# A change to a kernel

A Trainium2 kernel in raw Bass. Each change is traced through the code before it is run; then its result is given, and at the end why.

## The inputs

From the reference program:

~~~python
kernel_name = 'mk_lm_tower_d1_tok_ids1024_r4_139ce8'
~~~

The reference program's inputs, by name, type and shape:

~~~text
x: int32 [32, 128]
L0_tok_weight: float32 [16384, 64]
L0_tok_proj: float32 [64, 256]
L0_attn_ln_w: float32 [256]
L0_attn_ln_b: float32 [256]
L0_attn_wq: float32 [16, 256, 16]
L0_attn_wk: float32 [16, 256, 16]
L0_attn_wv: float32 [16, 256, 16]
L0_attn_wo: float32 [256, 256]
L0_ffn_router_w: float32 [8, 256]
L0_ffn_gate_w: float32 [8, 704, 256]
L0_ffn_up_w: float32 [8, 704, 256]
L0_ffn_down_w: float32 [8, 256, 704]
~~~

## The kernel

This version passes the check below. Parts that the changes do not touch are left out, as marked.

~~~python
from contextlib import ExitStack
import concourse.bass as bass
from concourse import mybir
F32 = mybir.dt.float32
BF16 = mybir.dt.bfloat16
F16 = mybir.dt.float16
I32 = mybir.dt.int32
U32 = mybir.dt.uint32
ALU = mybir.AluOpType
ACT = mybir.ActivationFunctionType
AX = mybir.AxisListType.X
P = 128
SEQS, SEQ = 32, 128
BUCKETS, RANK = 16384, 64
D, KC = 256, 2
HEADS, HD = 16, 16
EXPERTS, INNER = 8, 704
HALF = INNER // 2
# ... lines 19 to 21 left out
QUARTERS, QH = 4, 4
# ... lines 23 to 30 left out
FIRST_K = 4
RN = 96
PAIRS = 2 * SEQS
TILES = (2 * SEQS * SEQ + EXPERTS * (P - 1)) // P
# ... lines 35 to 37 left out
SCALE = HD ** -0.5
ROWS = 2 * HD
ZN = RANK + 1
# ... lines 41 to 47 left out
def wait(eng, sem, value):
    if isinstance(value, int) and value <= 0:
        return
    eng.wait_ge(sem, value)
def waits_apart(eng, met, *waits):
    waits = [(sem, value) for sem, value in waits if not isinstance(value, int) or value > 0]
    waits = [(sem, value if isinstance(value, int) else eng.to_reg(value)) for sem, value in waits]
    eng.wait_ge(*met)
    for sem, value in waits:
        eng.wait_ge(sem, value)
def build(nc, tokens, emb, proj, ln_w, ln_b, wq, wk, wv, wo, router, gate_up, down, out):
    xs = nc.dram_tensor("normed_tokens", (TOKENS, XW), F32).ap()
    ctx = ExitStack()
    with ctx:
        def sb(name, shape, dt=F32):
            return ctx.enter_context(nc.sbuf_tensor(name, shape, dt))
        def sem(name):
            return ctx.enter_context(nc.semaphore(name))
        bank = [ctx.enter_context(nc.psum_tensor(f"bank{n}", [P, 512], F32)) for n in range(8)]
        ident = sb("ident", [P, P])
        identb = sb("identb", [P, P], BF16)
        identh = sb("identh", [P, P], F16)
# ... lines 70 to 76 stand in the diff
        iota_tile = sb("iota_tile", [P, TILES])
        trash_row = sb("trash_row", [P, 1])
        iota_pair = sb("iota_pair", [P, PAIRS])
        place1 = sb("place1", [P, 1])
        iota_expert = sb("iota_expert", [P, EXPERTS])
        ln_mul = sb("ln_mul", [P, 2])
        ln_add = sb("ln_add", [P, 2])
        minus_half = sb("minus_half", [P, 2])
        proj_s = sb("proj_s", [P, D])
        wo_s = sb("wo_s", [P, KC, D])
# ... lines 87 to 101 left out
        centred = scaled[0:RANK, 3 * D:4 * D]
        centred_t = scaled[:, 4 * D:4 * D + KC * ZN].rearrange("p (c n) -> p c n", c=KC)
        row_mean = scaled[0:RANK, 5 * D:5 * D + 2]
        unit_max = sb("unit_max", [P, 2, 4])
        part_max = sb("part_max", [P, 2])
        exponent_i = sb("exponent_i", [P, 2], I32)
        exponent = sb("exponent", [P, 2])
        weight_scale = sb("weight_scale", [P, 2])
        exponents = sb("exponents", [P, EXPERTS, 2])
# ... lines 111 to 117 stand in the diff
        REGION = 8192
        region = sb("region", [P, REGION])
        used = [0]
        def part(*shape, dt=F32):
            n = 1
            for s in shape:
                n *= s
            words = n if dt not in (BF16, F16) else n // 2
            a = region[:, used[0]:used[0] + words]
# ... lines 127 to 142 left out
        v_half = part(2, HEADS * ROWS)
        spare = used[0]
        probs = part(QUARTERS, QH * P)
        probs_t = part(QUARTERS, QH * P)
        attn_t = part(KC, P)
        wqk_s = region[:, spare:spare + KC * 2 * D].rearrange("p (c n) -> p c n", c=KC)
        wv_s = region[:, spare + KC * 2 * D:spare + KC * 3 * D].rearrange("p (c n) -> p c n", c=KC)
        x2 = sb("x2", [P, 2, D])
# ... lines 151 to 158 left out
        minus_max = part(QUARTERS, QH)
        bnF, mvF, aF, rF, nmF = part(6), part(2), part(2), part(2), part(2)
        bnO, mvO, aO, rO, nmO = part(6), part(2), part(2), part(2), part(2)
# ... lines 162 to 188 left out
        first = sb("first", [P, TILES])
# ... lines 190 to 208 left out
        ld_tok, ld_att, ld_exp = sem("ld_tok"), sem("ld_att"), sem("ld_exp")
        const_v, const_p, const_q = sem("const_v"), sem("const_p"), sem("const_q")
        hashed = sem("hashed")
        p_sum, p_mean, p_mid, p_turned, p_scaled, fold_ps, fold_sb, both_e = (
            sem(n) for n in ("p_sum", "p_mean", "p_mid", "p_turned", "p_scaled", "fold_ps", "fold_sb", "both_e"))
        idx_ready = sem("idx_ready")
        emb_in = [sem("emb_in0"), sem("emb_in1")]
        embT_ps, embT_sb, h_ps = sem("embT_ps"), sem("embT_sb"), sem("h_ps")
        f_bn, f_mv, f_a, f_pow, f_nm, f_r1, z_sb, sum_sb, base_sb = (
            sem(n) for n in ("f_bn", "f_mv", "f_a", "f_pow", "f_nm", "f_r1", "z_sb", "sum_sb", "base_sb"))
        zT_ps, yT_sb, qk_ps, k_sb, q_sb, v_ps, v_sb = (
# ... lines 220 to 227 stand in the diff
        x2T_ps, x2T_sb, lg_ps = sem("x2T_ps"), sem("x2T_sb"), sem("lg_ps")
        c_max, c_idx, c_sub, c_exp, c_rec, c_w = (
            sem(n) for n in ("c_max", "c_idx", "c_sub", "c_exp", "c_rec", "c_w"))
        part_sb, max_part, e_int, e_diag, e_all, e_max, e_sb, scale_sb, e_put = (
            sem(n) for n in ("part_sb", "max_part", "e_int", "e_diag", "e_all", "e_max", "e_sb", "scale_sb", "e_put"))
        scaled_sb, w_hi, w_lo = sem("scaled_sb"), sem("w_hi"), sem("w_lo")
        x_hi, x_lo = sem("x_hi"), sem("x_lo")
        h_clear, hi_sb = sem("h_clear"), sem("hi_sb")
        hid_out = [sem("hid_out0"), sem("hid_out1")]
        zero_sb, zero_out = sem("zero_sb"), sem("zero_out")
        route, rank_ps = sem("route"), sem("rank_ps")
        oh_lo, oh_hi, oh_hp, oh_hc, tab_mm = (
            sem(n) for n in ("oh_lo", "oh_hi", "oh_hp", "oh_hc", "tab_mm"))
        m_sb, both_sb, counted = sem("m_sb"), sem("both_sb"), sem("counted")
        tile_sb, tok_sb, row_sb, gain_sb = sem("exp_of_sb"), sem("tok_sb"), sem("row_sb"), sem("gain_sb")
        tidx, ridx = sem("tidx"), sem("ridx")
        xe_in = [sem("xe_in0"), sem("xe_in1")]
        xeT_ps, xeT_sb = sem("xeT_ps"), sem("xeT_sb")
        gu_ps, silu_sb, hid2_sb, hT_ps, hT_sb, y_ps, y_sb = (
            sem(n) for n in ("gu_ps", "silu_sb", "hid2_sb", "hT_ps", "hT_sb", "y_ps", "y_sb"))
        w_half, w_slot = sem("w_half"), sem("w_slot")
        y_out = sem("y_out")
        block = ctx.enter_context(nc.Block())
# ... lines 251 to 258 stand in the diff
        LAST_I = FIRST_I + 2 * EXPERTS
        def unit_of(i, since):
            n = i - since
            return At(n // 2, n % 2) if 0 <= n < 2 * EXPERTS else None
        def run_sequences(step, eng):
            def straight(first, last):
                for i in range(first, last):
                    step(*(sequence(i + d) for d in (3, 2, 1, 0, -1, -2)), *(unit_of(i, FIRST_I + n) for n in (0, 2, 3)))
            def loop(first, last, units):
                with eng.Fori(first // 2, last // 2) as k:
                    for u in range(2):
                        measured = At(k - FIRST_K, u) if units else None
                        split = At(k - FIRST_K - 1, u) if units else None
                        step(*(At(k, u).plus(d) for d in (3, 2, 1, 0, -1, -2)), measured, split, split and split.plus(-1))
# ... lines 273 to 292 left out
        def _(eng):
# ... lines 294 to 305 left out
            def store(at):
                eng.wait_ge(hid_sb, at.i + 1)
                eng.dma_start(out[bass.ds(at.i * SEQ, SEQ), :], hidden[:, at.u, :]).then_inc(hid_out[at.u], 16)
                eng.wait_ge(x_lo, at.i + 1)
# ... lines 310 to 325 left out
        def _(eng):
            eng.memset(ident[:, :], 0.0).then_inc(const_p, 1)
# ... lines 328 to 336 left out
            eng.affine_select(out=ident[:, :], in_=ident[:, :], compare_op=ALU.not_equal, fill=1.0, base=0,
                              pattern=[[-1, P]], channel_multiplier=1).then_inc(const_q, 1)
            eng.affine_select(out=causal[:, :], in_=causal[:, :], compare_op=ALU.is_ge, fill=NEG, base=0,
                              pattern=[[0, QH], [-1, P]], channel_multiplier=1).then_inc(const_q, 1)
            eng.affine_select(out=before[:, :], in_=before[:, :], compare_op=ALU.is_gt, fill=0.0, base=0,
                              pattern=[[1, P]], channel_multiplier=-1).then_inc(const_q, 1)
            eng.affine_select(out=headmask[:, :], in_=headmask[:, :], compare_op=ALU.is_ge, fill=0.0, base=0,
                              pattern=[[-HD, 8]], channel_multiplier=1).then_inc(const_q, 1)
            eng.wait_ge(const_q, 4)
            eng.affine_select(out=headmask[:, :], in_=headmask[:, :], compare_op=ALU.is_ge, fill=0.0, base=HD - 1,
                              pattern=[[HD, 8]], channel_multiplier=-1).then_inc(const_q, 1)
# ... lines 348 to 362 left out
            def step(ahead, early, front, mid, back, chosen, measured, split, halved):
                if mid is not None:
                    waits_apart(eng, (hashed, 5), (sum_sb, mid.i + 1), (hid_sb, mid.i - 1))
# ... lines 366 to 370 left out
                if chosen is not None:
                    waits_apart(eng, (hashed, 5), (x2_sb, chosen.i + 1), (x2_out[chosen.u], 16 * chosen.k))
                    eng.tensor_copy(x_parts[:, chosen.u, 0:D], x2[:, chosen.u, :]).then_inc(x_hi, 1)
                    waits_apart(eng, (hashed, 5), (x_hi, chosen.i + 1))
                    eng.tensor_tensor(x_parts[:, chosen.u, D:2 * D], x2[:, chosen.u, :], x_parts[:, chosen.u, 0:D],
                                      ALU.subtract).then_inc(x_lo, 1)
                if halved is not None:
                    second_weights(halved, 1)
                if chosen is not None:
                    waits_apart(eng, (hashed, 5), (m_sb, chosen.i + 1))
                    eng.tensor_tensor(both_h[:, chosen.i, :], chosen_mask[:, chosen.i, 0, :], chosen_mask[:, chosen.i, 1, :],
                                      ALU.add).then_inc(both_sb, 1)
                    waits_apart(eng, (hashed, 5), (both_sb, chosen.i + 1), (counted, chosen.i))
                    eng.tensor_tensor(cum_h[:, chosen.i + 1, :], cum_h[:, chosen.i, :], both_h[:, chosen.i, :],
                                      ALU.add).then_inc(counted, 1)
                if halved is not None:
                    second_weights(halved, 2)
                if early is not None:
                    eng.wait_ge(emb_in[early.u], 32 * (early.k + 1))
                    wait(eng, z_sb, early.i - 1)
                    eng.tensor_tensor(both_emb[:, early.u, :], pair_emb[:, early.u, 0:RANK], pair_emb[:, early.u, RANK:2 * RANK],
                                      ALU.add).then_inc(both_e, 1)
                    eng.wait_ge(f_a, early.i + 1)
                    eng.tensor_tensor(rF[:, :], aF[:, :], minus_half[:, :], ALU.pow).then_inc(f_pow, 1)
                if back is not None:
                    eng.wait_ge(o_a, back.i + 1)
                    eng.tensor_tensor(rO[:, 0:1], aO[:, 0:1], minus_half[:, 0:1], ALU.pow).then_inc(o_pow, 1)
            run_sequences(step, eng)
            def weigh(g, u):
# ... lines 400 to 402 left out
                eng.tensor_tensor(hv[:, :, 1, :], hi,
                                  iota_pair[:, bass.ds(g * GROUP, GROUP)].unsqueeze(2).to_broadcast([P, GROUP, TILES]),
                                  ALU.mult).then_inc(oh_hc, 1)
# ... lines 406 to 422 left out
            def scatter(at):
# ... lines 424 to 427 left out
                eng.indirect_dma_start(
                    out=out, out_offset=bass.IndirectOffsetOnAxis(ap=row_idx[:, at.u:at.u + 1], axis=0),
                    in_=y_s[:, at.u, :], in_offset=None, compute_op=ALU.add,
# ... lines 431 to 444 left out
        def _(eng):
            eng.wait_ge(const_q, 5)
            eng.wait_ge(const_v, N_CONST)
            eng.wait_ge(ld_att, N_ATT)
            for c in range(KC):
                eng.wait_ge(p_mid, 1)
                mm = eng.transpose(VB[:, c * RANK:(c + 1) * RANK], centred[:, c * P:(c + 1) * P], ident[0:RANK, 0:RANK])
            mm.then_inc(p_turned, 1)
            eng.wait_ge(p_scaled, 2 * KC)
            for c in range(KC):
                mm = eng.matmul(FB[0:ZN, :], centred_t[:, c, :], wqk_s[:, c, :], start=(c == 0), stop=(c == KC - 1))
            mm.then_inc(fold_ps, 1)
            for c in range(KC):
                mm = eng.matmul(OB[0:ZN, 0:D], centred_t[:, c, :], wv_s[:, c, :], start=(c == 0), stop=(c == KC - 1))
            mm.then_inc(fold_ps, 1)
            eng.wait_ge(fold_sb, 3)
            def scores(at, two):
                if two == 0:
                    eng.wait_ge(k_sb, at.i + 1)
                wait(eng, exp_sb, 2 * at.i + two)
                wait(eng, dif_sb, 2 * at.i + two)
                for q in (2 * two, 2 * two + 1):
                    eng.matmul(S[q % 2][:, :], identb[:, :], causal[:, :], start=True, stop=False, skip_group_check=True)
                for m in range(KC):
                    for q in (2 * two, 2 * two + 1):
                        group = slice(q * ROWS, (q + 1) * ROWS)
                        mm = eng.matmul(S[q % 2][:, m * 2 * P:(m + 1) * 2 * P], q_t[group, at.u, m, :],
                                        k_masked[group, at.u, m * 2 * P:(m + 1) * 2 * P], start=False, stop=(m == KC - 1),
                                        skip_group_check=True)
                        if m == KC - 1:
                            mm.then_inc(s_ps, 1)
            def probs_turn(at, q):
                eng.wait_ge(dif_sb if q % 2 else exp_sb, 2 * at.i + q // 2 + 1)
                wait(eng, pT_sb, 4 * at.i + q - 1)
                for h in range(QH):
                    mm = eng.transpose(PT[q % 2][:, h * P:(h + 1) * P], probs[:, q, h * P:(h + 1) * P], ident[:, :])
                mm.then_inc(pT_ps, 1)
            def weigh_values(at, two):
                eng.wait_ge(pT_sb, 4 * at.i + 2 * two + 2)
                if two == 0:
                    eng.wait_ge(v_sb, at.i + 1)
                    wait(eng, attn_sb, at.i)
                for col in (0, D):
# ... lines 488 to 497 stand in the diff
                    mm = eng.transpose(dst[:, c * P:(c + 1) * P], src[:, c * P:(c + 1) * P], ident[:, :])
                mm.then_inc(done, 1)
            def step(ahead, early, front, mid, back, chosen, measured, split, halved):
                if mid is not None:
                    scores(mid, 0)
                if back is not None:
                    probs_turn(back, 2)
                    probs_turn(back, 3)
                if front is not None:
# ... lines 507 to 510 left out
                    eng.transpose(FB[0:ZN, 0:P], z[:, 0:ZN], ident[:, :]).then_inc(zT_ps, 1)
                if chosen is not None:
                    eng.wait_ge(x2_sb, chosen.i + 1)
                    wait(eng, c_idx, chosen.i)
                    turn(OB, x2[:, chosen.u, :], x2T_ps)
                if front is not None:
                    eng.wait_ge(yT_sb, front.i + 1)
                    for m in range(4):
                        mm = eng.matmul(FB[:, m * P:(m + 1) * P], zqk_s[:, m * P:(m + 1) * P], y_t[0:ZN, :],
                                        start=True, stop=True)
                    mm.then_inc(qk_ps, 1)
                if chosen is not None:
                    eng.wait_ge(x2T_sb, chosen.i + 1)
# ... lines 524 to 541 stand in the diff
                    wait(eng, k_sb, early.i)
                    eng.transpose(FB[:, 0:P], pair_emb[:, early.u, :], ident[:, :]).then_inc(embT_ps, 1)
                if mid is not None:
                    probs_turn(mid, 0)
                    probs_turn(mid, 1)
                if early is not None:
                    eng.wait_ge(embT_sb, early.i + 1)
                    wait(eng, v_sb, early.i)
# ... lines 550 to 558 stand in the diff
                if mid is not None:
                    weigh_values(mid, 0)
            run_sequences(step, eng)
            eng.wait_ge(counted, SEQS)
            bh = both_h[:, :, :].rearrange("p a b -> p (a b)")
            eng.matmul(bank[0][:, 0:NE], before[:, :], bh, start=True, stop=False)
            eng.matmul(bank[0][:, 0:NE], onesb[:, :], cum_h[:, 0:SEQS, :].rearrange("p a b -> p (a b)"), start=False, stop=True).then_inc(rank_ps, 1)
            eng.matmul(bank[1][:, 0:EXPERTS], onesb[:, :], cum_h[:, SEQS, :], start=True, stop=True).then_inc(rank_ps, 1)
            def fill(k, u, first=False, last=False):
                g = 2 * k + u
# ... lines 569 to 571 left out
                for c in range(GROUP):
                    mm = eng.matmul(bank[2][:, 0:2 * TILES], onehot_lo[:, u, c * P:(c + 1) * P],
                                    onehot_hv[:, u, c * 2 * TILES:(c + 1) * 2 * TILES],
                                    start=(first and c == 0), stop=(last and c == GROUP - 1))
                mm.then_inc(tab_mm, 1)
# ... lines 577 to 587 left out
            def tokens_turn(at):
                eng.wait_ge(xe_in[at.u], 16 * (at.k + 1))
                wait(eng, xeT_sb, at.i)
                for c in range(2 * KC):
                    mm = eng.transpose(turned_x[:, c * P:(c + 1) * P], xe_parts[:, at.u, c * P:(c + 1) * P], identh[:, :])
                mm.then_inc(xeT_ps, 1)
            def widen(at, e, half):
# ... lines 595 to 597 left out
                for g in range(2):
                    for c in range(KC):
                        for x_part, w_part in ((0, 0), (0, 1), (1, 0)):
                            mm = eng.matmul(bank[2 * half + g][:, 0:HALF],
# ... lines 602 to 605 left out
                mm.then_inc(gu_ps, 1)
            def inner_turn(at, half):
# ... lines 608 to 610 left out
                for c, w in enumerate(CHUNKS):
                    mm = eng.transpose(bank[4 + half][0:w, c * P:(c + 1) * P], h_s[:, half, c * P:c * P + w], ident[:, :])
                mm.then_inc(hT_ps, 1)
            def narrow(at, e):
                eng.wait_ge(hT_sb, 2 * at.i + 2)
                wait(eng, y_sb, at.i)
                for half in range(2):
                    for c, w in enumerate(CHUNKS):
                        for h_part, w_part in ((h_hi, 0), (h_hi, 1), (h_lo, 0)):
                            mm = eng.matmul(bank[6][:, 0:D], h_part[0:w, half, c * P:(c + 1) * P],
# ... lines 621 to 623 left out
                mm.then_inc(y_ps, 1)
# ... lines 625 to 641 left out
        def _(eng):
            eng.wait_ge(ld_att, N_ATT)
            def exps(at, q):
                n = 2 * at.i + q // 2
                eng.wait_ge(max_even, n + 1)
                for h in range(QH):
                    act = eng.activation(probs[:, q, h * P:(h + 1) * P], S[q % 2][:, h * P:(h + 1) * P], ACT.Exp,
                                         bias=minus_max[:, q, h:h + 1])
                act.then_inc(exp_sb, 1)
            for c in range(KC):
                eng.copy(centred_t[:, c, RANK:ZN], lnb_s[:, c:c + 1]).then_inc(p_scaled, 1)
            eng.wait_ge(p_turned, 1)
            for c in range(KC):
                eng.activation(centred_t[:, c, 0:RANK], VB[:, c * RANK:(c + 1) * RANK], ACT.Identity,
                               scale=lnw_s[:, c:c + 1]).then_inc(p_scaled, 1)
            eng.wait_ge(fold_ps, 1)
            for kind in range(2):
                eng.copy(zqk_s[:, kind * D:(kind + 1) * D].rearrange("p (m q n) -> p m q n", m=KC, q=QUARTERS),
                         FB[0:ZN, kind * D:(kind + 1) * D].rearrange("p (q m n) -> p m q n", q=QUARTERS, m=KC)).then_inc(fold_sb, 1)
            eng.wait_ge(fold_ps, 2)
            eng.copy(zv_s[:, :], OB[0:ZN, 0:D]).then_inc(fold_sb, 1)
            def scale_unit(at, j):
# ... lines 664 to 666 left out
                unit = (gu_s[:, at.k, at.u, 0, :], gu_s[:, at.k, at.u, 1, :], down_s[:, at.k, at.u, :])[j]
                eng.activation(whole, unit, ACT.Identity, scale=weight_scale[:, kind:kind + 1]).then_inc(scaled_sb, 1)
            def first_part(at, j):
                waits_apart(eng, (hashed, 5), (scaled_sb, 3 * at.i + j + 1))
                whole, hi, _ = weight_units(at)[j]
                eng.copy(hi, whole).then_inc(w_hi, 1)
            def probs_move(at, q):
                n = 4 * at.i + q
                eng.wait_ge(pT_ps, n + 1)
# ... lines 676 to 681 stand in the diff
                    eng.wait_ge(zT_ps, front.i + 1)
                    wait(eng, v_ps, front.i)
                    eng.copy(y_t[0:ZN, :], FB[0:ZN, 0:P]).then_inc(yT_sb, 1)
                if back is not None:
                    probs_move(back, 3)
                if chosen is not None:
                    eng.wait_ge(x2T_ps, chosen.i + 1)
                    wait(eng, lg_ps, chosen.i)
                    eng.copy(x2_t.rearrange("p a b -> p (a b)"), OB[:, 0:D]).then_inc(x2T_sb, 1)
                if front is not None:
                    eng.wait_ge(f_r1, front.i + 1)
                    wait(eng, base_sb, front.i)
                    eng.activation(new_base[:, :], VB[:, D:2 * D], ACT.Identity, bias=nmF[:, 0:1],
                                   scale=aF[:, 0:1]).then_inc(sum_sb, 1)
                if mid is not None:
                    exps(mid, 0)
                if front is not None:
                    eng.wait_ge(qk_ps, front.i + 1)
                    wait(eng, s_ps, 4 * front.i - 4)
# ... lines 701 to 710 stand in the diff
                    eng.copy(v_half[:, front.u, :].rearrange("p (g x e) -> p g x e", x=4, e=HD)[:, :, 0:4:3, :],
                             VB[:, 0:D].rearrange("p (g b e) -> p g b e", b=2, e=HD)).then_inc(v_sb, 1)
                if chosen is not None:
                    eng.wait_ge(c_sub, chosen.i + 1)
                    eng.activation(sorted_x, sorted_x, ACT.Exp, scale=1 / X_SCALE, accum_out=exp_sum).then_inc(c_exp, 1)
                if split is not None:
                    scale_unit(split, 0)
                if early is not None:
                    eng.wait_ge(embT_ps, early.i + 1)
# ... lines 720 to 723 left out
                if split is not None:
                    scale_unit(split, 1)
# ... lines 726 to 728 left out
                if split is not None:
                    first_part(split, 0)
                    scale_unit(split, 2)
                    first_part(split, 1)
                    first_part(split, 2)
            run_sequences(step, eng)
            def weigh(g, u):
# ... lines 736 to 738 left out
                eng.activation(hv[:, :, 0, :], hi, ACT.Identity, scale=place1[:, 0:1]).then_inc(oh_hp, 1)
# ... lines 740 to 744 left out
            def turned(at):
                eng.wait_ge(xeT_ps, at.i + 1)
                wait(eng, gu_ps, 2 * at.i - 2)
                eng.copy(xe_t[:, at.u, :], turned_x[:, 0:2 * KC * P]).then_inc(xeT_sb, 1)
            turned(tile_at(0))
            def step(prev, at, nxt, after):
                if at is None:
                    return
                for half in range(2):
                    n = 2 * at.i + half
                    waits_apart(eng, (gain_sb, 2), (gu_ps, n + 1), (hid2_sb, n - 1))
                    eng.activation(silu[:, half, :], bank[2 * half][:, 0:HALF], ACT.Silu,
                                   scale=gate_gain[:, bass.ds(at.i, 1)]).then_inc(silu_sb, 1)
                if nxt is not None:
                    turned(nxt)
                for half in range(2):
# ... lines 761 to 763 left out
                    eng.copy(h_hi[:, half, :], bank[4 + half][:, 0:3 * P]).then_inc(hi_sb, 1)
            run_tiles(step, eng)
        @block.vector
        def _(eng):
            eng.memset(scaled[:, 0:D], 0.0).then_inc(zero_sb, 1)
            eng.memset(onesb[:, :], 1.0).then_inc(const_v, 1)
# ... lines 770 to 772 left out
            eng.tensor_scalar(hash_s[:, :, 0], tok_s[:, :], 31.0, 7.0, ALU.mult, ALU.add).then_inc(hashed, 1)
            eng.tensor_scalar(hash_s[:, :, 1], tok_s[:, :], 131.0, 13.0, ALU.mult, ALU.add).then_inc(hashed, 1)
# ... lines 775 to 777 left out
            eng.memset(cum_h[:, 0, :], 0.0).then_inc(const_v, 1)
            eng.memset(ln_mul[:, 0:1], 1.0).then_inc(const_v, 1)
            eng.memset(ln_mul[:, 1:2], 1.0 + EPS).then_inc(const_v, 1)
            eng.memset(ln_add[:, 0:1], EPS).then_inc(const_v, 1)
            eng.memset(ln_add[:, 1:2], EPS * EPS).then_inc(const_v, 1)
            eng.wait_ge(const_p, 9)
            eng.tensor_scalar(trash_row[:, :], count_place, float(TOKENS - 1), None,
                              ALU.add).then_inc(const_v, 1)
            eng.tensor_copy(iota_tile[:, :], row_of[:, :]).then_inc(const_v, 1)
            eng.tensor_copy(iota_lo[:, :], count_lo).then_inc(const_v, 1)
            eng.tensor_copy(place1[:, :], count_place).then_inc(const_v, 1)
            eng.tensor_copy(iota_expert[:, :], count_expert).then_inc(const_v, 1)
            eng.wait_ge(const_q, 1)
            eng.tensor_copy(identb[:, :], ident[:, :]).then_inc(const_v, 1)
# ... lines 792 to 802 stand in the diff
            eng.wait_ge(ld_att, N_ATT)
            eng.tensor_reduce(row_mean[:, 0:1], proj_s[0:RANK, :], AX, ALU.add).then_inc(p_sum, 1)
            eng.wait_ge(p_sum, 1)
            eng.tensor_scalar(row_mean[:, 1:2], row_mean[:, 0:1], -1.0 / D, None, ALU.mult).then_inc(p_mean, 1)
            eng.wait_ge(p_mean, 1)
            eng.tensor_scalar(centred[:, :], proj_s[0:RANK, :], row_mean[:, 1:2], 0.5, ALU.add, ALU.mult).then_inc(p_mid, 1)
            def row_max(at, q):
                n = 2 * at.i + q // 2
                eng.wait_ge(s_ps, 4 * at.i + q + 1)
                if q % 2 == 0:
                    wait(eng, exp_sb, n - 1)
                eng.tensor_reduce(minus_max[:, q, :], S[q % 2][:, :].rearrange("p (h t) -> p h t", h=QH), AX,
                                  ALU.max, negate=True).then_inc(max_odd if q % 2 else max_even, 1)
            def differences(at, q):
# ... lines 817 to 819 left out
                eng.tensor_tensor(probs[:, q, :].rearrange("p (h t) -> p h t", h=QH),
                                  S[q % 2][:, :].rearrange("p (h t) -> p h t", h=QH),
                                  minus_max[:, q, :].unsqueeze(2).to_broadcast([P, QH, P]), ALU.add).then_inc(dif_sb, 1)
# ... lines 823 to 834 left out
            def exponents_of(at):
# ... lines 836 to 840 left out
                eng.tensor_tensor(exponent_diag, identb[:, :].unsqueeze(1).to_broadcast([P, 2, P]),
                                  exponent_i[:, :].unsqueeze(2).to_broadcast([P, 2, P]), ALU.mult).then_inc(e_diag, 1)
            def scale_of(at):
                eng.wait_ge(e_all, at.k + 1)
                wait(eng, e_put, at.k)
                eng.tensor_reduce(exponent[:, :], OB[:, 0:D].rearrange("p (v t) -> p v t", v=2), AX,
                                  ALU.max).then_inc(e_max, 1)
                eng.wait_ge(e_max, at.k + 1)
                eng.tensor_scalar(exponent[:, :], exponent[:, :], float(LEAST), None, ALU.max).then_inc(e_sb, 1)
                eng.wait_ge(e_sb, at.k + 1)
                wait(eng, scaled_sb, 6 * at.k)
                eng.tensor_scalar(weight_scale[:, :].bitcast(I32), exponent[:, :], -ONE_EXPONENT,
                                  (2 * BIAS - 1 + TOP) * ONE_EXPONENT, ALU.mult, ALU.add).then_inc(scale_sb, 1)
                eng.tensor_copy(exponents[:, at.k, :], exponent[:, :]).then_inc(e_put, 1)
            def keys(front):
                eng.wait_ge(q_sb, front.i + 1)
                wait(eng, s_ps, 4 * front.i - 4)
                eng.tensor_tensor(k_masked[:, front.u, :].rearrange("p (m a t) -> p m a t", m=KC, a=2),
                                  FB[:, 2 * P:4 * P].rearrange("p (m t) -> p m t", m=KC).unsqueeze(2).to_broadcast([P, KC, 2, P]),
                                  parity[:, :].unsqueeze(1).unsqueeze(3).to_broadcast([P, KC, 2, P]), ALU.mult).then_inc(k_sb, 1)
            h = VB[:, D:2 * D]
            logit = OB[:, D:D + EXPERTS]
            def step(ahead, early, front, mid, back, chosen, measured, split, halved):
                if front is not None:
                    eng.wait_ge(f_pow, front.i + 1)
                    wait(eng, sum_sb, front.i)
                    eng.tensor_scalar(nmF[:, 0:1], rF[:, 0:1], mvF[:, 0:1], -1.0, ALU.mult, ALU.mult).then_inc(f_nm, 1)
                    eng.wait_ge(both_e, front.i + 1)
                    wait(eng, zT_ps, front.i)
                    eng.tensor_scalar(z[:, 0:RANK], both_emb[:, front.u, :], rF[:, 1:2], None, ALU.mult).then_inc(z_sb, 1)
                    eng.wait_ge(f_nm, front.i + 1)
                    eng.tensor_scalar(aF[:, 0:1], rF[:, 0:1], 1.0, None, ALU.add).then_inc(f_r1, 1)
# ... lines 873 to 883 stand in the diff
                    differences(mid, 1)
                if measured is not None:
                    measure(measured)
                if split is not None and split.u == 0:
                    scale_of(split)
                if chosen is not None:
                    waits_apart(eng, (hashed, 5), (lg_ps, chosen.i + 1))
                    eng.max(sorted_l, logit).then_inc(c_max, 1)
                    eng.wait_ge(c_max, chosen.i + 1)
                    eng.tensor_scalar(sorted_x, sorted_l, sorted_l[:, 0:1], None, ALU.subtract).then_inc(c_sub, 1)
                    eng.max_index(place_of[:, :], sorted_l, logit).then_inc(c_idx, 1)
                    eng.wait_ge(c_idx, chosen.i + 1)
                    eng.tensor_tensor(chosen_mask[:, chosen.i, :, :], iota_expert[:, :].unsqueeze(1).to_broadcast([P, 2, EXPERTS]),
                                      place_of[:, 0:2].unsqueeze(2).to_broadcast([P, 2, EXPERTS]),
                                      ALU.is_equal).then_inc(m_sb, 1)
# ... lines 899 to 907 stand in the diff
                    eng.wait_ge(c_rec, chosen.i + 1)
                    eng.wait_ge(x_lo, chosen.i + 1)
# ... lines 910 to 915 stand in the diff
                    waits_apart(eng, (hashed, 5), (f_bn, early.i + 1))
                    eng.bn_aggr(mvF[:, :], bnF[:, :]).then_inc(f_mv, 1)
                    eng.wait_ge(f_mv, early.i + 1)
                    wait(eng, sum_sb, early.i)
                    eng.scalar_tensor_tensor(out=aF[:, :], in0=ln_mul[:, :], scalar=mvF[:, 1:2], in1=ln_add[:, :],
                                             op0=ALU.mult, op1=ALU.add).then_inc(f_a, 1)
                if mid is not None:
                    row_max(mid, 3)
                    differences(mid, 3)
                if measured is not None:
                    measure_down(measured)
                if back is not None:
                    eng.wait_ge(base_sb, back.i + 1)
                    eng.wait_ge(o_ps, back.i + 1)
                    wait(eng, hid_out[back.u], 16 * back.k)
                    eng.tensor_tensor(hidden[:, back.u, :], OB[:, D:2 * D], base[:, back.u, :], ALU.add).then_inc(hid_sb, 1)
                    waits_apart(eng, (hashed, 5), (hid_sb, back.i + 1))
                    eng.bn_stats(bnO[:, :], hidden[:, back.u, :]).then_inc(o_bn, 1)
                    waits_apart(eng, (hashed, 5), (o_bn, back.i + 1))
                    eng.bn_aggr(mvO[:, :], bnO[:, :]).then_inc(o_mv, 1)
                    eng.wait_ge(o_mv, back.i + 1)
                    eng.tensor_scalar(aO[:, 0:1], mvO[:, 1:2], EPS, X_SCALE ** -2, ALU.add, ALU.mult).then_inc(o_a, 1)
# ... lines 938 to 946 left out
            done(eng.tensor_scalar(count_i, bank[1][:, 0:EXPERTS], float(P - 1), None, ALU.add))
            done(eng.tensor_scalar(tiles_i, count_i, 7, None, ALU.arith_shift_right))
            for shift, a, b in ((1, tiles_i, ends), (2, ends, ends2), (4, ends2, ends)):
                steps[0] += 2
                eng.tensor_copy(b[:, 0:shift], a[:, 0:shift]).then_inc(route, 1)
                eng.tensor_tensor(b[:, shift:], a[:, shift:], a[:, 0:EXPERTS - shift], ALU.add).then_inc(route, 1)
                eng.wait_ge(route, steps[0])
            done(eng.tensor_tensor(starts, ends, tiles_i, ALU.subtract))
            done(eng.tensor_scalar(starts, starts, float(P), None, ALU.mult))
            done(eng.tensor_tensor(slots, bank[0][:, 0:NE].rearrange("p (a b) -> p a b", b=EXPERTS),
                                   starts.unsqueeze(1).to_broadcast([P, SEQS, EXPERTS]), ALU.add))
            done(eng.tensor_tensor(chosen_slots.rearrange("p (a c) b -> p a c b", c=2),
                                   slots.unsqueeze(2).to_broadcast([P, SEQS, 2, EXPERTS]), chosen_mask[:, :, :, :], ALU.mult))
            done(eng.tensor_reduce(pos_f, chosen_slots, AX, ALU.add))
# ... lines 961 to 963 left out
            def onehots(g, u):
# ... lines 965 to 967 left out
                eng.tensor_tensor(onehot_hi[:, u, 0:GROUP * TILES].rearrange("p (c t) -> p c t", c=GROUP),
                                  iota_tile[:, :].unsqueeze(1).to_broadcast([P, GROUP, TILES]),
                                  hi.unsqueeze(2).to_broadcast([P, GROUP, TILES]), ALU.is_equal).then_inc(oh_hi, 1)
                eng.tensor_tensor(onehot_lo[:, u, :].rearrange("p (c t) -> p c t", c=GROUP),
                                  iota_lo[:, :].unsqueeze(1).to_broadcast([P, GROUP, P]),
                                  lo.unsqueeze(2).to_broadcast([P, GROUP, P]), ALU.is_equal).then_inc(oh_lo, 1)
# ... lines 974 to 978 left out
            done(eng.tensor_tensor(cmp_f, iota_tile[:, :].unsqueeze(2).to_broadcast([P, TILES, EXPERTS]),
                                   ends.unsqueeze(1).to_broadcast([P, TILES, EXPERTS]), ALU.is_ge))
            done(eng.tensor_reduce(exp_f, cmp_f, AX, ALU.add))
# ... lines 982 to 988 left out
            done(eng.tensor_scalar(place_f, place, -1.0, 0.0, ALU.add, ALU.max))
            done(eng.scalar_tensor_tensor(out=place_f, in0=half_f, scalar=float(P), in1=place_f, op0=ALU.mult, op1=ALU.add))
            eng.tensor_copy(tok_of[:, :], place_f).then_inc(tok_sb, 1)
            done(eng.tensor_scalar(empty, place, 0.0, trash_row[:, 0:1], ALU.is_equal, ALU.mult))
            eng.tensor_tensor(row_of[:, :], empty, place_f, ALU.add).then_inc(row_sb, 1)
# ... lines 994 to 996 left out
            for v in range(2):
                done(eng.tensor_tensor(steps_t, cmp_f[:, :, 0:EXPERTS - 1],
                                       steps_e[:, v, :].unsqueeze(1).to_broadcast([P, TILES, EXPERTS - 1]), ALU.mult))
                done(eng.tensor_reduce(exponent_t[:, v, :], steps_t, AX, ALU.add))
                done(eng.tensor_scalar(exponent_t[:, v, :], exponent_t[:, v, :], exponents[:, 0, v:v + 1], None, ALU.add))
            for target, kind, sign, add in ((gate_gain[:, :], 0, 1, 1 - X_EXP - TOP),
                                            (up_gain[:, :], 0, -1, 2 * BIAS - 2 - X_EXP - TOP),
                                            (gain, 0, 1, 1), (gain2, 1, 1, 2 - TOP)):
                done(eng.tensor_scalar(target.bitcast(I32), exponent_t[:, kind, :], sign * ONE_EXPONENT,
                                       add * ONE_EXPONENT, ALU.mult, ALU.add))
            for _ in range(2):
                done(eng.tensor_tensor(gain2, gain, gain2, ALU.mult))
            done(eng.scalar_tensor_tensor(out=second[:, :], in0=half_f, scalar=-2.0, in1=pair, op0=ALU.mult, op1=ALU.add))
            done(eng.tensor_scalar(first[:, :], second[:, :], -1.0, 1.0, ALU.mult, ALU.add))
            eng.tensor_tensor(first[:, :], first[:, :], gain2, ALU.mult).then_inc(gain_sb, 1)
            eng.tensor_tensor(second[:, :], second[:, :], gain2, ALU.mult).then_inc(gain_sb, 1)
# ... lines 1013 to 1015 left out
            def product(at, half):
# ... lines 1017 to 1019 left out
                eng.scalar_tensor_tensor(out=h_s[:, half, :], in0=bank[2 * half + 1][:, 0:HALF],
                                         scalar=up_gain[:, bass.ds(at.i, 1)], in1=silu[:, half, :], op0=ALU.mult,
                                         op1=ALU.mult).then_inc(hid2_sb, 1)
# ... lines 1023 to 1027 left out
            def slot_weight(at):
                eng.wait_ge(xe_in[at.u], 16 * (at.k + 1))
                eng.tensor_tensor(w_part[:, :], xe[:, at.u, D:D + 1], first[:, bass.ds(at.i, 1)], ALU.mult).then_inc(w_half, 1)
                eng.wait_ge(w_half, at.i + 1)
                eng.scalar_tensor_tensor(out=slot_w[:, bass.ds(at.i, 1)], in0=xe[:, at.u, D + 1:D + 2],
                                         scalar=second[:, bass.ds(at.i, 1)], in1=w_part[:, :], op0=ALU.mult,
                                         op1=ALU.add).then_inc(w_slot, 1)
            def result(at):
                eng.wait_ge(y_ps, at.i + 1)
                wait(eng, y_out, 16 * (at.i - 1))
                eng.tensor_scalar(y_s[:, at.u, :], bank[6][:, 0:D], slot_w[:, bass.ds(at.i, 1)], None,
                                  ALU.mult).then_inc(y_sb, 1)
# ... lines 1040 to 1085 left out
~~~

## The check

Each version is built for the chip and then run in the instruction-level simulator with its race detector on. The run must end, and the outputs must be finite and agree with the reference within bounds. A version can fail by a data race, a semaphore race, a deadlock, NaN or inf, wrong values, a read of memory that it has not written, or a refusal by the build. The simulator fills memory that was never written with NaN and refuses most reads of bytes that still belong to an earlier tile.

## Change 1, to the kernel above

~~~diff
--- before.py
+++ after.py
@@ -70,7 +70,7 @@
         causal = sb("causal", [P, QH * P], BF16)
         headmask = sb("headmask", [P, 8])
         parity = sb("parity", [P, 2])
-        half_ones = sb("half_ones", [P, 2, ROWS])
+        head_ones = sb("head_ones", [P, QH * ROWS])
         before = sb("before", [P, P], BF16)
         onesb = sb("onesb", [P, P], BF16)
         iota_lo = sb("iota_lo", [P, P])
@@ -111,7 +111,9 @@
         tok_s = sb("tok_s", [P, SEQS], I32)
         hash_s = sb("hash_s", [P, SEQS, 2], I32)
         new_base = sb("new_base", [P, D])
-        norm = sb("norm", [P, D])
+        wide_rec = sb("wide_rec", [P, D])
+        sum_row = sb("sum_row", [P, P])
+        head_rec = sb("head_rec", [P, HEADS])
         base = sb("base", [P, 2, D])
         hidden = sb("hidden", [P, 2, D])
         place_of = sb("place_of", [P, EXPERTS], U32)
@@ -220,8 +222,8 @@
             sem(n) for n in ("zT_ps", "yT_sb", "qk_ps", "k_sb", "q_sb", "v_ps", "v_sb"))
         s_ps, max_even, max_odd, exp_sb, dif_sb, pT_ps, pT_sb, av_ps = (
             sem(n) for n in ("s_ps", "max_even", "max_odd", "exp_sb", "dif_sb", "pT_ps", "pT_sb", "av_ps"))
-        log_sb, rec_sb, attn_sb, o_ps, hid_sb = (
-            sem(n) for n in ("log_sb", "rec_sb", "attn_sb", "o_ps", "hid_sb"))
+        row_sums, sumT_ps, rec_sb, wide_sb, norm_ps, attn_sb, o_ps, hid_sb = (
+            sem(n) for n in ("row_sums", "sumT_ps", "rec_sb", "wide_sb", "norm_ps", "attn_sb", "o_ps", "hid_sb"))
         o_bn, o_mv, o_a, o_pow, o_nm, x2_sb = (
             sem(n) for n in ("o_bn", "o_mv", "o_a", "o_pow", "o_nm", "x2_sb"))
         x2_out = [sem("x2_out0"), sem("x2_out1")]
@@ -251,8 +253,9 @@
         S = [bank[0], bank[1]]
         PT = [bank[2], bank[3]]
         AV, FB, VB, OB = bank[4], bank[5], bank[6], bank[7]
+        sums, sums_t = AV[:, D:D + P], AV[:, D + P:D + 2 * P]
         N_ATT = 16 * 9
-        N_CONST = 20
+        N_CONST = 18
         def sequence(i):
             return At(i // 2, i % 2) if 0 <= i < SEQS else None
         FIRST_I = 2 * FIRST_K
@@ -488,10 +491,15 @@
                     for b in range(2):
                         for j in range(QUARTERS):
                             h = 8 * two + 2 * j + b
-                            rows = v_half[:, at.u, h * ROWS:(h + 1) * ROWS] if col == 0 else half_ones[:, b, :]
-                            mm = eng.matmul(AV[j * ROWS:(j + 1) * ROWS, col + two * P:col + (two + 1) * P], rows,
-                                            probs_t[:, h // QH, (h % QH) * P:(h % QH + 1) * P], start=(b == 0), stop=(b == 1),
-                                            skip_group_check=True)
+                            turned = probs_t[:, h // QH, (h % QH) * P:(h % QH + 1) * P]
+                            if col == 0:
+                                mm = eng.matmul(AV[j * ROWS:(j + 1) * ROWS, two * P:(two + 1) * P],
+                                                v_half[:, at.u, h * ROWS:(h + 1) * ROWS], turned, start=(b == 0),
+                                                stop=(b == 1), skip_group_check=True)
+                            else:
+                                n = 2 * two + b
+                                mm = eng.matmul(sums[j * ROWS:(j + 1) * ROWS, :], head_ones[:, n * ROWS:(n + 1) * ROWS],
+                                                turned, start=(n == 0), stop=(n == QH - 1), skip_group_check=True)
                 mm.then_inc(av_ps, 1)
             def turn(dst, src, done):
                 for c in range(KC):
@@ -524,18 +532,28 @@
                     for c in range(KC):
                         mm = eng.matmul(OB[:, D:D + RN], x2_t[:, c, :], rw_s[:, c, :], start=(c == 0), stop=(c == KC - 1))
                     mm.then_inc(lg_ps, 1)
+                if back is not None:
+                    weigh_values(back, 1)
                 if split is not None and split.u == 0:
                     eng.wait_ge(e_diag, split.k + 1)
+                    eng.wait_ge(c_idx, chosen.i + 1)
                     eng.matmul(OB[:, 0:D], onesb[:, :], exponent_diag.rearrange("p a b -> p (a b)"),
                                start=True, stop=True).then_inc(e_all, 1)
-                if back is not None:
-                    weigh_values(back, 1)
                 if front is not None:
                     eng.wait_ge(sum_sb, front.i + 1)
                     wait(eng, v_sb, front.i)
                     eng.matmul(VB[:, 0:D], y_t[0:ZN, :], zv_s[:, :], start=True, stop=True).then_inc(v_ps, 1)
+                if back is not None:
+                    eng.wait_ge(row_sums, back.i + 1)
+                    eng.transpose(sums_t, sum_row[:, :], ident[:, :]).then_inc(sumT_ps, 1)
                 if mid is not None:
                     scores(mid, 1)
+                if back is not None:
+                    eng.wait_ge(wide_sb, back.i + 1)
+                    wait(eng, c_idx, back.i)
+                    if split is not None and split.u == 0:
+                        eng.wait_ge(e_max, split.k + 1)
+                    turn(OB, wide_rec, norm_ps)
                 if early is not None:
                     eng.wait_ge(emb_in[early.u], 32 * (early.k + 1))
                     wait(eng, q_sb, early.i)
@@ -550,9 +568,6 @@
                     eng.matmul(VB[:, D:2 * D], emb_t[:, :], proj_s[:, :], start=True, stop=True).then_inc(h_ps, 1)
                 if back is not None:
                     eng.wait_ge(attn_sb, back.i + 1)
-                    wait(eng, c_idx, back.i)
-                    if split is not None and split.u == 0:
-                        eng.wait_ge(e_max, split.k + 1)
                     for c in range(KC):
                         mm = eng.matmul(OB[:, D:2 * D], attn_t[:, c, :], wo_s[:, c, :], start=(c == 0), stop=(c == KC - 1))
                     mm.then_inc(o_ps, 1)
@@ -676,6 +691,12 @@
                 wait(eng, av_ps, 2 * at.i + q // 2 - 1)
                 eng.activation(probs_t[:, q, :], PT[q % 2][:, :], ACT.Exp if q % 2 else ACT.Copy).then_inc(pT_sb, 1)
             def step(ahead, early, front, mid, back, chosen, measured, split, halved):
+                if chosen is not None:
+                    eng.wait_ge(o_nm, chosen.i + 1)
+                    wait(eng, x2T_ps, chosen.i - 1)
+                    wait(eng, x_lo, chosen.i - 1)
+                    eng.activation(x2[:, chosen.u, :], hidden[:, chosen.u, :], ACT.Identity, bias=nmO[:, 0:1],
+                                   scale=rO[:, 0:1]).then_inc(x2_sb, 1)
                 if back is not None:
                     probs_move(back, 2)
                 if front is not None:
@@ -701,10 +722,8 @@
                     eng.copy(q_t[:, front.u].rearrange("p a b -> p (a b)"), FB[:, 0:2 * P]).then_inc(q_sb, 1)
                 if back is not None:
                     eng.wait_ge(av_ps, 2 * back.i + 2)
-                    wait(eng, attn_sb, back.i)
-                    eng.activation(norm[:, :], AV[:, D:2 * D], ACT.Ln).then_inc(log_sb, 1)
-                    eng.wait_ge(log_sb, back.i + 1)
-                    eng.activation(norm[:, :], norm[:, :], ACT.Exp, scale=-1.0).then_inc(rec_sb, 1)
+                    wait(eng, sumT_ps, back.i)
+                    eng.copy(sum_row[:, :], sums).then_inc(row_sums, 1)
                 if front is not None:
                     eng.wait_ge(v_ps, front.i + 1)
                     wait(eng, av_ps, 2 * front.i - 2)
@@ -792,11 +811,10 @@
             eng.tensor_copy(identh[:, :], ident[:, :]).then_inc(const_v, 1)
             eng.wait_ge(const_q, 5)
             eng.tensor_reduce(parity[:, :], headmask.rearrange("p (r a) -> p a r", a=2), AX, ALU.add).then_inc(const_v, 1)
-            eng.memset(half_ones[:, 0, 0:HD], 1.0).then_inc(const_v, 1)
-            eng.memset(half_ones[:, 0, HD:ROWS], 0.0).then_inc(const_v, 1)
-            eng.memset(half_ones[:, 1, 0:HD], 0.0).then_inc(const_v, 1)
-            eng.memset(half_ones[:, 1, HD:ROWS], 1.0).then_inc(const_v, 1)
-            eng.wait_ge(const_v, 18)
+            eng.memset(head_ones[:, :], 0.0).then_inc(const_v, 1)
+            eng.wait_ge(const_v, 15)
+            eng.memset(head_ones[:, 0:QH * ROWS:ROWS + 1], 1.0).then_inc(const_v, 1)
+            eng.wait_ge(const_v, 16)
             eng.tensor_copy(iota_pair[:, :], iota_lo[:, 0:PAIRS])
             eng.memset(v_half.rearrange("p a b -> p (a b)"), 0.0).then_inc(const_v, 1)
             eng.memset(z[:, RANK:RANK + 1], 1.0).then_inc(const_v, 1)
@@ -873,11 +891,6 @@
                 if chosen is not None:
                     eng.wait_ge(o_pow, chosen.i + 1)
                     eng.tensor_scalar(nmO[:, 0:1], rO[:, 0:1], mvO[:, 0:1], -1.0, ALU.mult, ALU.mult).then_inc(o_nm, 1)
-                    eng.wait_ge(o_nm, chosen.i + 1)
-                    wait(eng, x2T_ps, chosen.i - 1)
-                    wait(eng, x_lo, chosen.i - 1)
-                    eng.tensor_scalar(x2[:, chosen.u, :], hidden[:, chosen.u, :], rO[:, 0:1], nmO[:, 0:1], ALU.mult,
-                                      ALU.add).then_inc(x2_sb, 1)
                 if mid is not None:
                     row_max(mid, 0)
                     row_max(mid, 1)
@@ -899,9 +912,14 @@
                 if front is not None:
                     keys(front)
                 if back is not None:
+                    eng.wait_ge(sumT_ps, back.i + 1)
+                    eng.reciprocal(head_rec.rearrange("p (w j b) -> p w j b", w=2, b=2),
+                                   sums_t.rearrange("p (j x) -> p j x", j=QUARTERS)[:, :, 0:QH]
+                                   .rearrange("p j (w b) -> p w j b", w=2)).then_inc(rec_sb, 1)
                     eng.wait_ge(rec_sb, back.i + 1)
-                    wait(eng, o_ps, back.i)
-                    eng.tensor_tensor(attn_t.rearrange("p a b -> p (a b)"), AV[:, 0:D], norm[:, :], ALU.mult).then_inc(attn_sb, 1)
+                    wait(eng, norm_ps, back.i)
+                    eng.tensor_copy(wide_rec.rearrange("p (h e) -> p h e", e=HD),
+                                    head_rec[:, :].unsqueeze(2).to_broadcast([P, HEADS, HD])).then_inc(wide_sb, 1)
                 if chosen is not None:
                     eng.wait_ge(c_exp, chosen.i + 1)
                     eng.reciprocal(exp_rec, exp_sum).then_inc(c_rec, 1)
@@ -910,6 +928,10 @@
                     eng.tensor_scalar(x_out[:, chosen.u, D:D + 2], sorted_x[:, 0:2], exp_rec, None, ALU.mult).then_inc(c_w, 1)
                 if mid is not None:
                     row_max(mid, 2)
+                if back is not None:
+                    eng.wait_ge(norm_ps, back.i + 1)
+                    wait(eng, o_ps, back.i)
+                    eng.tensor_tensor(attn_t.rearrange("p a b -> p (a b)"), AV[:, 0:D], OB[:, 0:D], ALU.mult).then_inc(attn_sb, 1)
                 if early is not None:
                     waits_apart(eng, (hashed, 5), (h_ps, early.i + 1))
                     eng.bn_stats(bnF[:, :], h).then_inc(f_bn, 1)
~~~

### Trace

1. Hunks in order.
 - `half_ones` becomes `head_ones` [P,128].
 - `norm` is replaced by `wide_rec`, `sum_row`, `head_rec`.
 - `log_sb` goes; `row_sums, sumT_ps, wide_sb, norm_ps` come in.
 - `sums` is AV columns 256..383 and `sums_t` is AV columns 384..511 (bank 4). N_CONST goes from 20 to 18.
 - PE `weigh_values`: row sums accumulate in `sums` over both calls.
 - PE step: `weigh_values(back, 1)` moves up, the e_all matmul gains a c_idx wait, and a transpose to `sums_t` and a turn of `wide_rec` into OB[:,0:256] are added.
 - PE output projection loses its c_idx and e_max waits.
 - ACT: x2 is now made here, and `sum_row` replaces Ln/Exp.
 - DVE constants, removal of x2, reciprocal and widening, and a later attn product reading AV and OB.

2. Do the constants agree? Four memsets become two, so 20 - 2 = 18. The old wait of 18 came after four memsets, which leaves 14 before them; the first new memset makes 15 and the second 16. Both waits match. The stride `0:128:33` hits 0, 33, 66, 99, which is column n of block n. The zero fill is waited for before the ones are written. PE waits for N_CONST.

3. Is x2 on ACT ordered? It waits `o_nm >= chosen.i + 1`, plus x2T_ps and x_lo for the slot. The next `hidden` write to the same slot follows an o_ps from PE's next step, and PE had waited x2_sb in this one. The rewrites of nmO, rO and mvO follow DVE's wait on lg_ps of this step, which depends on x2T_sb and so on x2_sb. These close.

4. Is `sum_row` fully written? Each quadrant j receives a 32-row output, so four quadrants give 128 rows. The ACT copy waits av_ps 2*back.i+2, and its own overwrite waits sumT_ps. The transpose waits row_sums. The access is ordered and no row is unwritten.

5. Which row holds which head? h = 8*two + 2*j + b and n = 2*two + b, so the target row is 32j+n. After the transpose, `sums_t` column 32j+n is read as (j, w, b) and permuted to (w, j, b), giving index 8w+2j+b. The mapping is right.

6. Do the sums survive across the two calls? Take sequence 0, quadrant j=0.
 - Step i=0, `weigh_values(mid, 0)`: the col==0 matmuls write AV[0:32, 0:128]. Then n=0 has start=True on `sums`, and n=1 has start=False and adds. Rows 0 and 1 hold the sums of heads 0 and 1.
 - Step i=1, `weigh_values(back, 1)`: the col==0 pass runs first, on AV[0:32, 128:256], with `start=(b == 0)`, hence start=True at b=0.
 The Trainium skill's PSUM page says such a first matmul clears the written bits over the whole 2 KiB bank in the quadrants it writes, without clearing data. `sums` lies in that same bank and quadrant, so its bits are now clear.
 - The col==D pass then issues n=2 with start=False. With clear bits this overwrites instead of adding. `head_ones` block 2 is one only in column 2, so rows 0 and 1 are overwritten with 0. n=3 then adds a zero to those rows.

7. Could the order or another matmul save rows 0 and 1? The loop is `for col in (0, D)`, with b and j inside, so every quadrant gets its col==0 start before any n=2. No matmul re-adds n=0 or n=1 afterwards. The old code completed each pair inside one call, so a later start did no harm. Here rows 32j and 32j+1 end as 0 for every j.

8. What follows from the zeros? ACT copies them, PE transposes them, and DVE executes `eng.reciprocal(head_rec..., sums_t...)`. For w=0 all eight heads have a sum of 0, so the reciprocal is inf. `wide_rec` carries inf in columns 0..127. `turn(OB, wide_rec, norm_ps)` moves it through the identity. This happens in step 1, on sequence 0.

9. Is the new attn product legal? `AV[:, 0:D]` and `OB[:, 0:D]` are both PSUM tensor inputs of one VectorE instruction. The Trainium skill's PSUM page allows at most one; the chip reads the second as zeros with no error. Whether the builder refuses it is not shown. On silicon alone this would give wrong attention.

10. Does the added c_idx wait hold? At i=10, chosen.i is 8 and split is unit 0 with u=0. PE executes `eng.wait_ge(c_idx, chosen.i + 1)`, that is 9, before the matmul that increments e_all. DVE runs `scale_of(split)`, which waits `e_all >= 1`, and only below it reaches `max_index(...).then_inc(c_idx, 1)` for chosen 8. c_idx stands at 8, from chosen 0..7. PE waits for DVE and DVE waits for PE, so step 10 hangs on every schedule. Steps without an even split unit do not meet this.

11. Is OB otherwise ordered? The turn waits `c_idx, back.i`, which equals chosen.i+1 and covers the logits, and it waits e_max where the bank was used for exponents. The projection follows attn_sb, which follows norm_ps and c_idx. The removed waits are therefore covered.

12. Weighing. Three faults stand: lost sums giving inf in step 1, a two-PSUM operand in step 1, and a circular wait in step 10. The builder's view of the operand pair is unknown, so a refusal is possible. The inf arises nine steps before the hang, and the simulator follows the written bits, so the forecast is a non-finite value on the way, with the hang next in line if the run continues past it.

Verdict before the run: it produces NaN or inf (chance of passing: 2 in 100).

### Result

The version was refused by the build.

~~~text
AssertionError: tensor_tensor: in0 and in1 cannot both be in PSUM; an instruction reads at most one non-scalar input from PSUM (copy one to SBUF first)
  line 962, in _: run_sequences(step, eng)
  line 276, in run_sequences: straight(-3, 4)
  line 269, in straight: step(*(sequence(i + d) for d in (3, 2, 1, 0, -1, -2)), *(unit_of(i, FIRST_I + n) for n in (0, 2, 3)))
  line 934, in step: eng.tensor_tensor(attn_t.rearrange("p a b -> p (a b)"), AV[:, 0:D], OB[:, 0:D], ALU.mult).then_inc(attn_sb, 1)
~~~

## Trying a fix

Step 9 found the fault in the message: `in0` is `AV[:, 0:D]` and `in1` is `OB[:, 0:D]`, at line 934. One needs an SBUF copy; `wide_rec` is free after `norm_ps`. Steps 6 and 10 name two more faults, mended here too.

~~~diff
--- before.py
+++ after.py
@@ -223,6 +223,6 @@
         s_ps, max_even, max_odd, exp_sb, dif_sb, pT_ps, pT_sb, av_ps = (
             sem(n) for n in ("s_ps", "max_even", "max_odd", "exp_sb", "dif_sb", "pT_ps", "pT_sb", "av_ps"))
-        row_sums, sumT_ps, rec_sb, wide_sb, norm_ps, attn_sb, o_ps, hid_sb = (
-            sem(n) for n in ("row_sums", "sumT_ps", "rec_sb", "wide_sb", "norm_ps", "attn_sb", "o_ps", "hid_sb"))
+        row_sums, sumT_ps, rec_sb, wide_sb, norm_ps, norm_sb, attn_sb, o_ps, hid_sb = (
+            sem(n) for n in ("row_sums", "sumT_ps", "rec_sb", "wide_sb", "norm_ps", "norm_sb", "attn_sb", "o_ps", "hid_sb"))
         o_bn, o_mv, o_a, o_pow, o_nm, x2_sb = (
             sem(n) for n in ("o_bn", "o_mv", "o_a", "o_pow", "o_nm", "x2_sb"))
@@ -488,5 +488,5 @@
                     eng.wait_ge(v_sb, at.i + 1)
                     wait(eng, attn_sb, at.i)
-                for col in (0, D):
+                for col in ((0, D), (D, 0))[two]:
                     for b in range(2):
                         for j in range(QUARTERS):
@@ -537,5 +537,4 @@
                 if split is not None and split.u == 0:
                     eng.wait_ge(e_diag, split.k + 1)
-                    eng.wait_ge(c_idx, chosen.i + 1)
                     eng.matmul(OB[:, 0:D], onesb[:, :], exponent_diag.rearrange("p a b -> p (a b)"),
                                start=True, stop=True).then_inc(e_all, 1)
@@ -931,6 +930,8 @@
                 if back is not None:
                     eng.wait_ge(norm_ps, back.i + 1)
+                    eng.tensor_copy(wide_rec[:, :], OB[:, 0:D]).then_inc(norm_sb, 1)
+                    eng.wait_ge(norm_sb, back.i + 1)
                     wait(eng, o_ps, back.i)
-                    eng.tensor_tensor(attn_t.rearrange("p a b -> p (a b)"), AV[:, 0:D], OB[:, 0:D], ALU.mult).then_inc(attn_sb, 1)
+                    eng.tensor_tensor(attn_t.rearrange("p a b -> p (a b)"), AV[:, 0:D], wide_rec[:, :], ALU.mult).then_inc(attn_sb, 1)
                 if early is not None:
                     waits_apart(eng, (hashed, 5), (h_ps, early.i + 1))
~~~

The product then reads one PSUM tensor. In the second call the sums add before the value matmuls clear the bits, and the data stay. Without the `c_idx` wait, `e_all` can rise before `scale_of`. Rewriting `wide_rec` follows the transposes, and the next widening follows `attn_sb` through `sumT_ps`. One more semaphore is used. The left-out lines around the moved work, and races the refusal hid, are the remaining risk; a pass is likelier than not. Chance of passing: 77 in 100.

The patched version passed the check.

The run confirms the four edits together in the simulator; the patched version was not run on a chip, and no edit ran alone, so the order in `weigh_values` and the removed wait are not each proven. The patch cures the fault. It gives up one line of the change, the `c_idx` wait before the `e_all` matmul, and puts a copy and a wait between `norm_ps` and the product.

## Why change 1 failed

The rule that decides the case is a limit on one VectorE instruction: at most one of its tensor inputs may lie in PSUM. The Trainium skill's PSUM page states it, and the builder enforces it while the instruction is being written, before any simulation. Before the change the second input was `norm`, made with `sb`, so only `AV[:, 0:D]` came from PSUM.

Two further rules bear on the repair, although no run showed either fault alone. A matmul with `start=True` clears the written bits of its whole bank in the quadrants it writes, so it must not come between two additions to an open group there. The older code finished each pair of row sums inside one call. And an engine must not wait for a count that another engine raises only after waiting for work that the first issues behind that wait: before the matmul that raises `e_all`, the older code waited only for `c_idx` to reach `chosen.i`, which earlier sequences supply, not for `chosen.i + 1`.

On a chip. The build refuses this version, so no program exists and nothing reaches a chip.

The trace in hindsight. Step 9 reached the pair and the rule, then left it at "Whether the builder refuses it is not shown". Step 12 then ranked by simulated steps, although a refusal comes before all of them. The check's own text lists a refusal by the build among the ways to fail, and the replaced line kept `norm` in SBUF.

The other two faults hold on recount, but neither was run alone. For step 6, the patched version issues the second call's sums ahead of its value matmuls: the bits are still set when n=2 and n=3 add, and the later clearing leaves the data. For step 10, it drops the `c_idx` wait. `scale_of` stands above `max_index` in the vector engine's stream, so the matmul that it waits for cannot follow that sequence's `c_idx`.

To carry over. When a vector instruction with two tensor inputs gets a new source, write down the memory of both. Two in PSUM break the rule; for `tensor_tensor` the message shows a refusal at build time, which outranks any NaN or hang that only a run could show.
